# A change to a kernel

A Trainium2 kernel in raw Bass. Each change is traced through the code before it is run; then its result is given, and at the end why.

## The inputs

From the reference program:

~~~python
kernel_name = 'mk_decoder_preln_d1_seqx_r8_2d7449'
~~~

The reference program's inputs, by name, type and shape:

~~~text
x: float32 [2, 256, 512]
ctx_4096: float32 [2, 512, 512]
L0_attn_norm_w: float32 [512]
L0_attn_in_proj_w: float32 [18560, 512]
L0_attn_conv_w: float32 [10240, 4]
L0_attn_conv_b: float32 [10240]
L0_attn_dt_bias: float32 [128]
L0_attn_A_log: float32 [128]
L0_attn_Dp: float32 [128]
L0_attn_gnorm_w: float32 [8192]
L0_attn_out_proj_w: float32 [512, 8192]
L0_xattn_x1_scale: float32 [1]
L0_xattn_x1_zp: float32 [1]
L0_xattn_x2_scale: float32 [1]
L0_xattn_x2_zp: float32 [1]
L0_ffn_W_up: float32 [512, 512]
L0_ffn_gate_w: float32 [4, 512]
L0_ffn_expert_bias: float32 [4]
L0_ffn_lora_A: float32 [4, 8, 512]
L0_ffn_lora_B: float32 [4, 512, 8]
~~~

## The kernel

This version passes the check below. Parts that the changes do not touch are left out, as marked.

~~~python
from contextlib import ExitStack
import numpy as np
import concourse.bass as bass
from concourse import mybir
P = 128
D_MODEL = 512
KT = D_MODEL // P
TOK = 512
BLK = TOK // P
SEQS, SEQ = 2, 256
GROUPS = 8
PAIRS = 8
# ... lines 13 to 16 left out
WRING = 3
LEAD = 2
RING = 4
HALF = PAIRS // 2
TAPS = 4
PAD_TILES = 4
ROW = 32
# ... lines 24 to 38 left out
def decoder_program(nc, x, w_in, conv_tab, d_tab, gn_tab, nw_tab, dtb_tab, alog_tab, w_out, ctx_in,
# ... lines 40 to 43 left out
    with ExitStack() as stack:
        def sem(name):
            return stack.enter_context(nc.semaphore(name))
# ... lines 47 to 49 left out
        def put(name, shape, dt, at=None):
            size = int(np.prod(shape[1:])) * (2 if dt == BF16 else 4)
            where = top[0] if at is None else at[0]
            t = nc.alloc_sbuf_tensor_at(name, shape, dt, offset=where)
            place[name] = where
            if at is None:
                top[0] = where + (size + 31) // 32 * 32
            else:
                at[0] = where + (size + 31) // 32 * 32
            return t
        acc = put("acc", [P, BLK, D_MODEL], F32)
# ... lines 61 to 63 left out
        ones_f = put("ones_f", [P, 2], F32)
        half_f = put("half_f", [P, BLK], F32)
        ones_r = put("ones_r", [ROW + 2, P], F32R)
# ... lines 67 to 71 left out
        dt_all = put("dt_all", [P, BLK, P], F32)
        dtd_all = put("dtd_all", [P, SEQS, P], F32)
# ... lines 74 to 82 left out
        mv = put("mv", [P, BLK, 2], F32)
        var_e = put("var_e", [P, BLK], F32)
        rstd_t = put("rstd_t", [P, BLK], F32)
# ... lines 86 to 104 left out
        cacc = put("cacc", [P, 2, SEQS, SEQ], F32)
        th = put("th", [P, 2, TOK], F32)
        thg = put("thg", [P, TOK], F32)
        wo_raw = put("wo_raw", [P, 2, D_MODEL], F32)
        h_hi = put("h_hi", [P, KT, TOK], F32R)
        h_lo = put("h_lo", [P, KT, TOK], F32R)
        w_raw = put("w_raw", [P, WRING, D_MODEL], F32)
        w_hi = put("w_hi", [P, WRING, D_MODEL], F32R)
        w_lo = put("w_lo", [P, WRING, D_MODEL], F32R)
# ... lines 114 to 118 left out
        at = [place["y_hi"]]
        xt = put("xt", [P, BLK, D_MODEL], F32, at)
        hs = put("hs", [P, BLK, D_MODEL], F32, at)
        wdt_raw = put("wdt_raw", [P, D_MODEL], F32, at)
# ... lines 123 to 128 stand in the diff
        dt_h = put("dt_h", [P, TOK], F32, at)
        ac_h = put("ac_h", [P, TOK], F32, at)
        acs_h = put("acs_h", [P, TOK], F32, at)
        acs_hi = put("acs_hi", [P, TOK], F32R, at)
        acs_lo = put("acs_lo", [P, TOK], F32R, at)
        dtd_h = put("dtd_h", [P, SEQS, P], F32, at)
        one_row = put("one_row", [P, P], F32, at)
        nw = put("nw", [P, KT], F32, at)
        dtb = put("dtb", [P, 1], F32, at)
        alog = put("alog", [P, 1], F32, at)
        neg_a = put("neg_a", [P, 1], F32, at)
        ms_e = put("ms_e", [P, BLK], F32, at)
        rms = put("rms", [P, BLK], F32, at)
        both = put("both", [P, BLK], F32, at)
        assert at[0] <= top[0]
        at = [place["h_hi"]]
# ... lines 145 to 154 left out
        at = [place["hid"]]
# ... lines 156 to 158 left out
        at = [place["decay"]]
# ... lines 160 to 170 left out
        ps_p = [stack.enter_context(nc.psum_tensor(f"ps_p{i}", [P, TOK], F32)) for i in range(2)]
        ps_a = stack.enter_context(nc.psum_tensor("ps_a", [P, 2, TOK], F32))
        ps_t = stack.enter_context(nc.psum_tensor("ps_t", [P, TOK], F32))
        ps_y = stack.enter_context(nc.psum_tensor("ps_y", [P, TOK], F32))
        ps_o = stack.enter_context(nc.psum_tensor("ps_o", [P, TOK], F32))
        ps_x = stack.enter_context(nc.psum_tensor("ps_x", [P, TOK], F32))
        x_in = [sem(f"x_in{b}") for b in range(BLK)]
        tabs_in = sem("tabs_in")
# ... lines 179 to 186 left out
        pool_pre = sem("pool_pre")
        vec_pre = sem("vec_pre")
        act_pre = sem("act_pre")
        pe_pre = sem("pe_pre")
# ... lines 191 to 194 left out
        conved = sem("conved")
        conv_tanh = sem("conv_tanh")
        silu_made = sem("silu_made")
        gate_tanh = sem("gate_tanh")
        gate_made = sem("gate_made")
        conv_tab_set = sem("conv_tab_set")
# ... lines 201 to 260 left out
            return (g + (u + by) // PAIRS, (u + by) % PAIRS)
        def exists(last, u, by):
# ... lines 263 to 280 stand in the diff
            return 3 + 2 * u
        def conv_of(t):
            return t if t < 2 else 1 + t // 2
        def free_slot(g, u):
            return O_CREDIT + 2 * BLK * g - (BLK if u < HALF else 0)
        def turn_bank(k):
# ... lines 287 to 294 stand in the diff
                past(sp, w_lo_made, TILES * p + t - WRING + 1)
                sp.dma_start(w_raw[:, t % WRING, :],
                             w_in[bass.ds(TILES * p + t, 1)].rearrange("o p d -> p (o d)")
                             ).then_inc(w_in_s[t % WRING], 16)
# ... lines 299 to 309 left out
            for b in range(BLK):
                sp.dma_start(xt[:, b], x_blocks[:, b]).then_inc(x_in[b], 16)
            sp.dma_start(wdt_raw[:], w_in[TILES * GROUPS]).then_inc(wdt_in, 16)
            for dst, src in ((nw, nw_tab), (dtb, dtb_tab), (alog, alog_tab), (conv_all, conv_tab)):
                sp.dma_start(dst[:], src).then_inc(tabs_in, 16)
            for t in range(WRING):
                load_w(0, t)
# ... lines 317 to 345 stand in the diff
            def weights_ahead(g, u, i):
                p, v = following(g, u, LEAD)
                t = hid_tile(v) + i - (1 if u == 6 else 0)
                return p, t + 5
            run_steps(sp, step)
            sp.wait_ge(proj_made, TILES * GROUPS)
            sp.wait_ge(w_lo_made, TILES * GROUPS + 2)
            for s_w in range(WRING):
                sp.wait_ge(w_in_s[s_w], 16 * ((TILES * GROUPS + 4 - s_w) // WRING + 1))
# ... lines 355 to 358 left out
            sp.wait_ge(y_made, CREDIT + PAIRS * GROUPS)
            sp.dma_start(lb[:], lora_b).then_inc(ffn_in, 16)
            for b in range(BLK):
                sp.wait_ge(out_made, b + 1)
                sp.dma_start(out_blocks[:, b], acc[:, b, :]).then_inc(stored, 16)
            sp.wait_ge(stored, 16 * BLK)
        @block.gpsimd
        def _(pool):
            nc.gpsimd.memset(half_f[:], -0.5).then_inc(pool_pre, 1)
            for i, ap in enumerate((ident, ident_bf, mask_bf)):
                nc.gpsimd.memset(ap[:], 0.0).then_inc(pool_pre, 1)
            nc.gpsimd.memset(ones_f[:], 1.0).then_inc(pool_pre, 1)
            nc.gpsimd.memset(one_row[:], 1.0).then_inc(pool_pre, 1)
            pool.wait_ge(pool_pre, 6)
            for ap in (ident, ident_bf):
                nc.gpsimd.affine_select(out=ap[:], in_=ap[:], compare_op=ALU.not_equal, fill=1.0, base=0,
                                        pattern=[[-1, P]], channel_multiplier=1).then_inc(pool_pre, 1)
            nc.gpsimd.affine_select(out=mask_bf[:], in_=mask_bf[:], compare_op=ALU.is_ge, fill=MASKED,
                                    base=0, pattern=[[0, BLK], [1, P]],
                                    channel_multiplier=-1).then_inc(pool_pre, 1)
            pool.sem_inc(cdec_made, CREDIT)
            pool.sem_inc(y_lo_made, CREDIT)
            pool.wait_ge(vec_pre, V_VAR)
# ... lines 382 to 387 stand in the diff
                pool.wait_ge(e_made, PAIRS * g + u + 1)
                pool.wait_ge(y_made, CREDIT + PAIRS * g + u - 1)
                for h in range(2):
                    ins = nc.gpsimd.tensor_tensor(c_dec[:, u % 2, h], eacs[:, u % 2, h], c_cur[:], ALU.mult)
                ins.then_inc(cdec_made, 1)
            def low_part(g, u):
                pool.wait_ge(y_hi_made, PAIRS * g + u + 1)
                pool.wait_ge(o_made, free_slot(g, u))
                nc.gpsimd.tensor_tensor(y_lo[:, u, :], yg[:, u % 2, :], y_hi[:, u, :].bitcast(F32),
                                        ALU.subtract).then_inc(y_lo_made, 1)
# ... lines 398 to 401 left out
            c_decayed(0, 0)
            def step(g, u, last, first):
# ... lines 404 to 410 stand in the diff
            for i in range(2 * SEQS):
                s = slice(2 * (i % SEQS), 2 * (i % SEQS) + 2)
                pool.wait_ge(var_set, i + 1)
                nc.gpsimd.tensor_tensor(rstd_t[:, s], var_e[:, s], half_f[:, 0:2],
                                        ALU.pow).then_inc(rstd_set, 1)
        @block.scalar
# ... lines 417 to 424 stand in the diff
                act.wait_ge(w_in_s[t % WRING], 96 * p + 16 * (t // WRING + 1))
# ... lines 426 to 446 stand in the diff
                i = conv_of(t)
                act.wait_ge(conved, 3 * (CONVS * p + i) + 3)
                nc.scalar.activation(th[:, i % 2, :], cacc[:, i % 2].rearrange("c b t -> c (b t)"),
                                     ACT.Tanh).then_inc(conv_tanh, 1)
# ... lines 451 to 457 stand in the diff
                nc.scalar.activation(
                    eacs[:, u % 2], ps_a[:].rearrange("n h (b c i) -> n h b c i", b=SEQS, c=2)[:, :, :, 1, :],
                    ACT.Exp).then_inc(e_made, 1)
            def exp_decay(g, u):
# ... lines 462 to 465 left out
                for h in range(2):
                    for b in range(BLK):
                        ins = nc.scalar.activation(
                            decay[:, u % 2, h, b * P:(b + 1) * P], ps_a[:, h, b * P:(b + 1) * P], ACT.Exp,
                            bias=nacs_g[:, b, 2 * u + h:2 * u + h + 1])
                ins.then_inc(l_made, 1)
            def keep_state(g, u):
                act.wait_ge(state_made, CREDIT + PAIRS * g + u + 1)
                act.wait_ge(y_made, CREDIT + PAIRS * g + u - 1)
                nc.scalar.copy(prev[:, u % 2], ps_x[:, 0:2 * P].rearrange("n (b c) -> n b c", b=SEQS)
                               ).then_inc(prev_made, 1)
            def high_and_square(g, u):
                act.wait_ge(yg_made, PAIRS * g + u + 1)
                act.wait_ge(o_made, free_slot(g, u))
                nc.scalar.activation(y_hi[:, u, :], yg[:, u % 2, :], ACT.Copy).then_inc(y_hi_made, 1)
                act.wait_ge(ysum_made, CREDIT + PAIRS * g + u - 1)
                nc.scalar.activation(ysq[:, u % 2, :], yg[:, u % 2, :], ACT.Square).then_inc(ysq_made, 1)
            def hi_part_out(g, u):
# ... lines 484 to 487 left out
                nc.scalar.activation(wo_hi[:, u, :], wo_raw[:, u % 2, :], ACT.Copy,
                                     scale=gn_g[:, u:u + 1]).then_inc(wo_hi_made, 1)
# ... lines 490 to 496 left out
                nc.scalar.copy(c_cur[:], c_t[:].rearrange("n (b c i) -> n b c i", b=SEQS, c=2)[:, :, 1, :]
                               ).then_inc(c_copied, 1)
# ... lines 499 to 536 stand in the diff
                    exp_rows(*nxt)
                hi_part_out(g, u)
                if ahead:
                    hi_part(p, hid_tile(v) + 2 if u != 6 else 3)
                if u == 6 and not last:
                    tanh_conv(g + 1, 0)
                if near:
                    exp_decay(*nxt)
                if u == 7 and near:
                    keep_bc(nxt[0])
                high_and_square(g, u)
                if u == 6 and ahead:
                    tap(p, 1)
# ... lines 550 to 557 stand in the diff
                    hi_part(p, hid_tile(v) + 3)
# ... lines 559 to 565 stand in the diff
                if u == 5 and not last:
                    hi_part(g + 1, 2)
                    act.wait_ge(conv_tab_set, g + 2)
                    tap(g + 1, 0)
# ... lines 570 to 575 left out
            for s in range(SEQS):
                for k in range(KT):
                    act.wait_ge(n_turned, KT * s + k + 1)
                    nc.scalar.copy(n_tt[:, k, 2 * s * P:2 * (s + 1) * P],
                                   turn_bank(k)[:, 0:2 * P]).then_inc(n_kept, 1)
        @block.tensor
        def _(pe):
# ... lines 583 to 586 left out
            def three(bank, stat_hi, stat_lo, mov_hi, mov_lo, first, last):
                nc.tensor.matmul(bank, stat_hi, mov_hi, start=first, stop=False)
                nc.tensor.matmul(bank, stat_lo, mov_hi, start=False, stop=False)
# ... lines 590 to 601 stand in the diff
            for k in range(KT):
                pe.wait_ge(vec_pre, V_HLO + k)
                ins = three(ps_x[:], wdt_hi[:, k * P:(k + 1) * P], wdt_lo[:, k * P:(k + 1) * P],
                            h_hi[:, k, :], h_lo[:, k, :], k == 0, k == KT - 1)
# ... lines 606 to 612 stand in the diff
                elif t == 2:
                    past(pe, conved, 3 * (CONVS * p + 1))
                elif t == 3:
                    past(pe, conved, 3 * (CONVS * p + 2))
                elif t % 2 == 0:
                    pe.wait_ge(conved, 3 * (CONVS * p + conv_of(t)))
                else:
                    pe.wait_ge(gate_made, PAIRS * p + t // 2 - 1)
# ... lines 621 to 627 stand in the diff
                past(pe, hcd_made, PAIRS * g + u)
                if u == 0:
# ... lines 630 to 635 left out
            def spread(g, u):
                pe.wait_ge(rows_in[u % 2], 32 * HALF * g + 32 * (u // 2 + 1))
                past(pe, l_made, PAIRS * g + u)
                for h in range(2):
                    r = slice(ROW * h, ROW * h + 2)
                    ins = nc.tensor.matmul(ps_a[:, h, :], ones_r[r, :], rows[r, u % 2, :], start=True, stop=True)
                ins.then_inc(acs_spread, 1)
            def add_mask(g, u):
                pe.wait_ge(e_made, PAIRS * g + u + 1)
                for h in range(2):
                    ins = nc.tensor.matmul(ps_a[:, h, :], ident_bf[:],
                                           mask_bf[:].rearrange("j b i -> j (b i)"),
                                           start=False, stop=True, skip_group_check=True)
                ins.then_inc(acs_masked, 1)
            def states(g, u):
                pe.wait_ge(hcd_made, PAIRS * g + u + 1)
                if u == 0:
                    pe.wait_ge(cb_kept, g + 1)
                    pe.wait_ge(btok_made, g + 1)
                else:
                    pe.wait_ge(prev_made, CREDIT + PAIRS * g + u)
                if u == 1:
                    past(pe, ss_kept, g)
                for b in range(SEQS):
                    ins = nc.tensor.matmul(ps_x[:, b * P:(b + 1) * P], b_tok[:, b, :],
                                           hcd[:, u % 2, b, :], start=True, stop=True)
                ins.then_inc(state_made, 1)
# ... lines 663 to 702 left out
            def out_half(g, half, b):
                if b == 0:
                    pe.wait_ge(y_lo_made, CREDIT + PAIRS * g + HALF * (half + 1))
                    pe.wait_ge(wo_lo_made, CREDIT + PAIRS * g + HALF * (half + 1))
# ... lines 707 to 719 left out
            pe.wait_ge(vec_pre, V_ACS)
            for b in range(BLK):
                ins = nc.tensor.transpose(ps_y[:, b * P:(b + 1) * P], acs_h[:, b * P:(b + 1) * P], ident[:])
            ins.then_inc(pe_pre, 1)
# ... lines 724 to 745 stand in the diff
                    spread(*nxt)
# ... lines 747 to 753 stand in the diff
                elif near:
                    turn_hid(*nxt)
                if u == 6 and ahead:
                    project(p, 1)
                if ahead:
# ... lines 759 to 771 stand in the diff
                if u == 5 and not last:
                    project(g + 1, 0)
            run_steps(pe, step)
# ... lines 775 to 849 left out
        def _(dve):
            pre = [0]
            def mark(ins):
                ins.then_inc(vec_pre, 1)
                pre[0] += 1
                return pre[0]
# ... lines 856 to 861 left out
            for b in range(BLK):
                dve.wait_ge(vec_pre, b + 1)
                mark(nc.vector.bn_aggr(mv[:, b, :], stats[:, b, :]))
# ... lines 865 to 874 stand in the diff
            mark(nc.vector.tensor_tensor(both[:], both[:], mv[:, :, 1], ALU.mult))
            dve.wait_ge(vec_pre, pre[0])
# ... lines 877 to 890 stand in the diff
            def conv_table(p):
                past(dve, conved, 3 * CONVS * p)
                nc.vector.tensor_copy(conv_g[:], conv_all[:, bass.ds(p, 1)].rearrange(
                    "c o u k -> c (o u) k")).then_inc(conv_tab_set, 1)
                dve.wait_ge(conv_tab_set, p + 1)
            conv_table(0)
            def lo_part(p, t):
                dve.wait_ge(w_hi_made, TILES * p + t + 1)
# ... lines 899 to 956 stand in the diff
                    dst = cacc[:, i % 2, :, j:SEQ]
                    nc.vector.scalar_tensor_tensor(
                        out=dst, in0=src[:, :, 0:SEQ - j], scalar=conv_g[:, i, TAPS - 1 - j:TAPS - j],
                        in1=dst, op0=ALU.mult, op1=ALU.add).then_inc(conved, 1)
            def silu(p, t):
                i = conv_of(t)
                dve.wait_ge(conv_tanh, CONVS * p + i + 1)
                dst = hid[:, (i - 2) % RING, :] if i >= 2 else (b_t, c_t)[i][:]
                if i == 1:
                    past(dve, c_copied, p)
                nc.vector.scalar_tensor_tensor(
                    out=dst, in0=th[:, i % 2, :], scalar=1.0, in1=cacc[:, i % 2].rearrange("c b t -> c (b t)"),
                    op0=ALU.add, op1=ALU.mult).then_inc(silu_made, 1)
# ... lines 970 to 976 stand in the diff
                dve.wait_ge(y_made, CREDIT + PAIRS * g + u - 1)
                src = ps_t[:].rearrange("t (b h c) -> t b h c", b=BLK, h=2)
                heads = slice(2 * u, 2 * u + 2)
# ... lines 980 to 988 left out
            def mix(g, u):
# ... lines 990 to 993 left out
                nc.vector.tensor_tensor(m, m, cb[:].rearrange("j b i -> j (b i)").unsqueeze(1).to_broadcast(
                    [P, 2, TOK]), ALU.mult).then_inc(m_made, 1)
            def gated(g, u):
                dve.wait_ge(y_made, CREDIT + PAIRS * g + u + 1)
                nc.vector.scalar_tensor_tensor(out=y1[:], in0=hid[:, u % RING, :], scalar=d_g[:, u:u + 1],
                                               in1=ps_y[:], op0=ALU.mult, op1=ALU.add).then_inc(y1_made, 1)
# ... lines 1000 to 1004 left out
            def add_squares(g, u):
# ... lines 1006 to 1009 left out
                else:
                    dve.wait_ge(ysum_made, CREDIT + PAIRS * g + u)
                    ins = nc.vector.tensor_tensor(ysum[:], ysum[:], ysq[:, u % 2, :], ALU.add)
# ... lines 1013 to 1023 left out
            def add_out(g, b):
# ... lines 1025 to 1030 left out
                nc.vector.scalar_tensor_tensor(
                    out=acc[:, b, :], in0=o_part[:, b, :], scalar=rstd_g[:, b:b + 1],
                    in1=acc[:, b, :], op0=ALU.mult, op1=ALU.add).then_inc(o_added, 1)
            def keep_cb(g):
                dve.wait_ge(cb_made, g + 1)
                nc.vector.tensor_copy(cb[:].rearrange("j b i -> j (b i)"), ps_x[:]).then_inc(cb_kept, 1)
            def head_tables(g):
                h = bass.ds(HEADS * g, HEADS)
                nc.vector.tensor_copy(nacs_g[:], nacs_all[:, :, h])
                nc.vector.tensor_copy(dt_g[:], dt_all[:, :, h])
                nc.vector.tensor_copy(dtd_g[:], dtd_all[:, :, h]).then_inc(head_tabs, 1)
                dve.wait_ge(head_tabs, g + 1)
            def out_tables(g):
                past(dve, y1_made, PAIRS * g)
                dve.wait_ge(wo_lo_made, CREDIT + PAIRS * g)
                nc.vector.tensor_copy(d_g[:], d_all[:, bass.ds(g, 1)].rearrange("c o u -> c (o u)"))
# ... lines 1047 to 1094 stand in the diff
                    silu_gate(*nxt)
                if u == 6 and not last:
                    lo_part(g + 1, 2)
                    conv(g + 1, 0)
                if u == 0:
                    out_tables(g)
                lo_part_out(g, u)
# ... lines 1102 to 1108 stand in the diff
                elif near:
                    tokens_hid(*nxt)
                if u == 6 and not last:
# ... lines 1112 to 1118 left out
                    lo_part(p, 4)
                if ahead:
                    conv(p, hid_tile(v))
# ... lines 1122 to 1128 stand in the diff
                if last and u >= 6:
                    context_levels(u - 6)
            done = [0]
# ... lines 1132 to 1147 left out
            def scales():
                dve.wait_ge(proj_made, TILES * GROUPS)
                dve.wait_ge(w_lo_made, TILES * GROUPS + 2)
                dve.wait_ge(w_in_s[(TILES * GROUPS + 4) % WRING], 16 * ((TILES * GROUPS + 4) // WRING + 1))
# ... lines 1152 to 1259 left out
            for s in range(SEQS):
                dve.wait_ge(zm_turned, s + 1)
                nc.vector.tensor_copy(zm_t[:, 2 * s:2 * s + 2].rearrange("z b t -> z (b t)"),
                                      ps_p[1][0:LORA, 2 * s * P:2 * (s + 1) * P]).then_inc(zmt_kept, 1)
                for b in (2 * s, 2 * s + 1):
                    dve.wait_ge(f_made, b + 1)
# ... lines 1266 to 1282 stand in the diff
    from concourse.bass_utils import run_bass_kernel_spmd as run
    a = {k: np.asarray(v) for k, v in inputs.items()}
    d_inner = GROUPS * PAIRS * P
# ... lines 1286 to 1296 left out
    conv = np.concatenate([a["L0_attn_conv_w"], a["L0_attn_conv_b"][:, None]], axis=1)
# ... lines 1298 to 1329 left out
~~~

## The check

Each version is built for the chip and then run in the instruction-level simulator with its race detector on. The run must end, and the outputs must be finite and agree with the reference within bounds. A version can fail by a data race, a semaphore race, a deadlock, NaN or inf, wrong values, a read of memory that it has not written, or a refusal by the build. The simulator fills memory that was never written with NaN and refuses most reads of bytes that still belong to an earlier tile.

## Change 1, to the kernel above

~~~diff
--- before.py
+++ after.py
@@ -123,6 +123,7 @@
         wdt_hi = put("wdt_hi", [P, D_MODEL], F32R, at)
         wdt_lo = put("wdt_lo", [P, D_MODEL], F32R, at)
         dtx = put("dtx", [P, TOK], F32, at)
+        dt_abs = put("dt_abs", [P, TOK], F32, at)
         ex = put("ex", [P, TOK], F32, at)
         zz = put("zz", [P, 2, TOK], F32, at)
         poly = put("poly", [P, TOK], F32, at)
@@ -263,18 +264,14 @@
             return not last or u + by < PAIRS
         def run_steps(eng, step):
             for u in range(HALF):
-                step(0, u, False, u)
+                step(0, u, False, True)
             with eng.Fori(0, GROUPS - 1) as g:
                 for u in range(HALF, PAIRS):
-                    step(g, u, False, None)
+                    step(g, u, False, False)
                 for u in range(HALF):
-                    step(g + 1, u, False, None)
+                    step(g + 1, u, False, False)
             for u in range(HALF, PAIRS):
-                step(GROUPS - 1, u, True, None)
-        def projects(u, last, first):
-            return exists(last, u, LEAD) and (first is None or u + LEAD >= RING)
-        def finishes(u, last, first):
-            return exists(last, u, LEAD - 1) and (first is None or u - 1 + LEAD >= RING)
+                step(GROUPS - 1, u, True, False)
         def hid_tile(u):
             return 2 + 2 * u
         def gate_tile(u):
@@ -287,8 +284,13 @@
             return ps_t if k % 2 == 0 else ps_y
         def turn_bank_bf(k):
             return turn_bank(k)[:, 0:TOK // 2].bitcast(BF16)
+        def bank_of(p, t):
+            if isinstance(p, int) and p == 0 and t in (2, 3):
+                return (ps_o, ps_x)[t - 2]
+            return ps_p[t % 2]
         last_group = GROUPS - 1
         block = stack.enter_context(nc.Block())
+        h_banks = [ps_t, ps_y, ps_o, ps_a[:, 0, :]]
         @block.sync
         def _(sp):
             def load_w(p, t):
@@ -317,29 +319,27 @@
             for dst, src in ((d_all, d_tab), (gn_all, gn_tab)):
                 sp.dma_start(dst[:], src).then_inc(tabs_in, 16)
             sp.dma_start(cst[:], consts.to_broadcast([P, 8])).then_inc(tabs_in, 16)
-            load_w(0, 3)
-            load_w(0, 4)
+            for t in range(WRING, 2 + 2 * LEAD + WRING):
+                load_w(0, t)
             sp.wait_ge(vec_pre, V_ACS_SPLIT)
             for i, part in enumerate((acs_hi, acs_lo)):
                 sp.dma_start(acs_rows[i].rearrange("q h t -> (q h) t"), part[:].bitcast(F32)
                              ).then_inc(rows_out, 16)
-            load_w(0, 5)
-            load_w(0, 6)
             sp.wait_ge(rows_out, 32)
             load_rows(0, 0)
             load_rows(0, 1)
-            for t in range(2, 2 + 2 * RING):
-                load_w(0, t + 5)
             load_wo(0, 0)
             load_wo(0, 1)
+            for t in range(2 + 2 * LEAD + WRING, 2 + 2 * LEAD + 5):
+                load_w(0, t)
             def step(g, u, last, first):
                 if exists(last, u, 2):
                     load_rows(*following(g, u, 2))
-                if projects(u, last, first):
+                if exists(last, u, LEAD):
                     load_w(*weights_ahead(g, u, 0))
                 if exists(last, u, 2):
                     load_wo(*following(g, u, 2))
-                if projects(u, last, first):
+                if exists(last, u, LEAD):
                     load_w(*weights_ahead(g, u, 1))
                     if u == 5 and not last or u == 6:
                         load_w(*weights_ahead(g, u, 2))
@@ -382,6 +382,10 @@
             nc.gpsimd.tensor_tensor(rstd_t[:], var_e[:], half_f[:], ALU.pow).then_inc(pool_pre, 1)
             pool.wait_ge(vec_pre, V_MS)
             nc.gpsimd.tensor_tensor(rms[:], ms_e[:], half_f[:], ALU.pow).then_inc(pool_pre, 1)
+            for b in range(BLK):
+                pool.wait_ge(act_pre, A_HS + b)
+                nc.gpsimd.tensor_tensor(acc[:, b, :], acc[:, b, :], xt[:, b, :], ALU.add
+                                        ).then_inc(pool_pre, 1)
             def c_decayed(g, u):
                 if u == 0:
                     pool.wait_ge(c_copied, g + 1)
@@ -404,7 +408,7 @@
                 if exists(last, u, 1):
                     c_decayed(*following(g, u, 1))
                 low_part(g, u)
-                if u == 0 and first is None:
+                if u == 0 and not first:
                     norm(g - 1)
             run_steps(pool, step)
             norm(last_group)
@@ -417,8 +421,6 @@
         def _(act):
             act.sem_inc(ysq_made, CREDIT)
             act.sem_inc(prev_made, CREDIT)
-            act.wait_ge(tabs_in, 16 * 7)
-            nc.scalar.activation(neg_a[:], alog[:], ACT.Exp).then_inc(act_pre, 1)
             act.wait_ge(wdt_in, 16)
             nc.scalar.activation(wdt_hi[:], wdt_raw[:], ACT.Copy).then_inc(act_pre, 1)
             def hi_part(p, t):
@@ -426,21 +428,29 @@
                 past(act, proj_made, TILES * p + t - WRING + 1)
                 nc.scalar.activation(w_hi[:, t % WRING, :], w_raw[:, t % WRING, :],
                                      ACT.Copy).then_inc(w_hi_made, 1)
+            act.wait_ge(pool_pre, G_CONST + 2)
+            for b in range(BLK):
+                act.wait_ge(vec_pre, V_ACC + b)
+                nc.scalar.activation(hs[:, b, :], acc[:, b, :], ACT.Copy, scale=rms[:, b:b + 1]
+                                     ).then_inc(act_pre, 1)
             hi_part(0, 0)
-            hi_part(0, 1)
+            act.wait_ge(tabs_in, 16 * 7)
             for k in range(KT):
                 act.wait_ge(pe_pre, k + 1)
-                nc.scalar.activation(h_hi[:, k, :], turn_bank(k)[:], ACT.Copy,
+                nc.scalar.activation(h_hi[:, k, :], h_banks[k][:], ACT.Copy,
                                      scale=nw[:, k:k + 1]).then_inc(act_pre, 1)
-            act.wait_ge(vec_pre, V_DTX)
-            nc.scalar.activation(ex[:], dtx[:], ACT.Abs).then_inc(act_pre, 1)
-            act.wait_ge(act_pre, 7)
-            nc.scalar.activation(ex[:], ex[:], ACT.Exp, scale=-1.0).then_inc(act_pre, 1)
+            hi_part(0, 1)
+            hi_part(0, 2)
+            nc.scalar.activation(neg_a[:], alog[:], ACT.Exp).then_inc(act_pre, 1)
+            act.wait_ge(pe_pre, PE_DT)
+            nc.scalar.activation(dt_abs[:], ps_x[:], ACT.Abs, bias=dtb[:, 0:1]).then_inc(act_pre, 1)
+            act.wait_ge(act_pre, A_ABS)
+            nc.scalar.activation(ex[:], dt_abs[:], ACT.Exp, scale=-1.0).then_inc(act_pre, 1)
             def tap(p, t):
                 i = conv_of(t)
                 act.wait_ge(proj_made, TILES * p + t + 1)
                 past(act, silu_made, CONVS * p + i - 1)
-                nc.scalar.activation(cacc[:, i % 2].rearrange("c b t -> c (b t)"), ps_p[t % 2][:],
+                nc.scalar.activation(cacc[:, i % 2].rearrange("c b t -> c (b t)"), bank_of(p, t)[:],
                                      ACT.Identity, bias=conv_g[:, i, TAPS:TAPS + 1],
                                      scale=conv_g[:, i, TAPS - 1:TAPS]).then_inc(tapped, 1)
             def tanh_conv(p, t):
@@ -451,7 +461,7 @@
             def tanh_gate(p, u):
                 act.wait_ge(proj_made, TILES * p + gate_tile(u) + 1)
                 past(act, gate_made, PAIRS * p + u)
-                nc.scalar.activation(thg[:], ps_p[1][:], ACT.Tanh, scale=0.5).then_inc(gate_tanh, 1)
+                nc.scalar.activation(thg[:], bank_of(p, gate_tile(u))[:], ACT.Tanh, scale=0.5).then_inc(gate_tanh, 1)
             def exp_rows(g, u):
                 act.wait_ge(acs_spread, PAIRS * g + u + 1)
                 act.wait_ge(cdec_made, CREDIT + PAIRS * g + u - 1)
@@ -499,38 +509,36 @@
             def keep_half(g, b):
                 act.wait_ge(o_made, O_CREDIT + 2 * BLK * g + b + 1)
                 nc.scalar.copy(o_part[:, b, :], ps_o[:]).then_inc(o_kept, 1)
+            act.wait_ge(conv_tab_set, 1)
             for t in (0, 1):
-                act.wait_ge(conv_tab_set, 1)
-                hi_part(0, t + 2)
+                hi_part(0, t + WRING)
                 tap(0, t)
-                tanh_conv(0, t)
+            hi_part(0, 5)
+            tanh_gate(0, 0)
             act.wait_ge(vec_pre, V_ACS)
             for b in range(SEQS):
                 nc.scalar.activation(dtd_h[:, b, :], acs_h[:, 2 * b * P:(2 * b + 1) * P], ACT.Exp,
                                      scale=-1.0, bias=acs_h[:, (2 * b + 1) * P - 1:(2 * b + 1) * P]
                                      ).then_inc(act_pre, 1)
-            hi_part(0, 4)
-            tap(0, 2)
-            hi_part(0, 5)
-            tanh_conv(0, 2)
-            tanh_gate(0, 0)
             act.wait_ge(pe_pre, PE_ACS_T)
             nc.scalar.activation(nacs_all[:].rearrange("t b h -> t (b h)"), ps_y[:], ACT.Copy,
                                  scale=-1.0).then_inc(act_pre, 1)
+            tanh_conv(0, 0)
+            tanh_conv(0, 1)
+            tap(0, 2)
+            exp_rows(0, 0)
+            hi_part(0, 6)
+            tanh_conv(0, 2)
             keep_bc(0)
-            exp_rows(0, 0)
+            tap(0, 4)
             exp_decay(0, 0)
-            for u in range(1, RING):
-                hi_part(0, hid_tile(u) + 2)
-                tap(0, hid_tile(u))
-                hi_part(0, hid_tile(u) + 3)
-                if u == 1:
-                    keep_state(0, 0)
-                tanh_conv(0, hid_tile(u))
-                tanh_gate(0, u)
+            hi_part(0, 7)
+            tanh_conv(0, 4)
+            keep_state(0, 0)
+            tanh_gate(0, 1)
             def step(g, u, last, first):
                 near = exists(last, u, 1)
-                ahead = projects(u, last, first)
+                ahead = exists(last, u, LEAD)
                 p, v = following(g, u, LEAD)
                 nxt = following(g, u, 1)
                 if near:
@@ -550,8 +558,6 @@
                     hi_part(p, 4)
                 if ahead:
                     tap(p, hid_tile(v))
-                if near and u != 7:
-                    keep_state(*nxt)
                 if u == 6 and ahead:
                     tanh_conv(p, 1)
                 if ahead:
@@ -559,7 +565,7 @@
                     tanh_conv(p, hid_tile(v))
                 if u >= HALF:
                     keep_half(g, u - HALF)
-                if near and u == 7:
+                if near:
                     keep_state(*nxt)
                 if ahead:
                     tanh_gate(p, v)
@@ -590,12 +596,10 @@
                 return nc.tensor.matmul(bank, stat_hi, mov_lo, start=False, stop=last)
             pe.wait_ge(pool_pre, G_CONST)
             for k in range(KT):
-                if k >= 2:
-                    pe.wait_ge(vec_pre, V_HLO + k - 2)
                 for b in range(BLK):
                     if k == 0:
-                        pe.wait_ge(vec_pre, V_HS + b)
-                    ins = nc.tensor.transpose(turn_bank(k)[:, b * P:(b + 1) * P],
+                        pe.wait_ge(act_pre, A_HS + b)
+                    ins = nc.tensor.transpose(h_banks[k][:, b * P:(b + 1) * P],
                                               hs[:, b, k * P:(k + 1) * P], ident[:])
                 ins.then_inc(pe_pre, 1)
             pe.wait_ge(vec_pre, V_WDT)
@@ -606,7 +610,12 @@
             ins.then_inc(pe_pre, 1)
             def project(p, t):
                 pe.wait_ge(w_lo_made, TILES * p + t + 1)
-                if t == 0:
+                if isinstance(p, int) and p == 0 and t < 6:
+                    if t == 3:
+                        pe.wait_ge(vec_pre, V_DTX)
+                    elif t > 3:
+                        pe.wait_ge(conved, 3 * (t - 3))
+                elif t == 0:
                     past(pe, conved, 3 * CONVS * p)
                 elif t == 1:
                     past(pe, gate_made, PAIRS * p)
@@ -621,7 +630,7 @@
                 s = t % WRING
                 for k in range(KT):
                     w = slice(k * P, (k + 1) * P)
-                    ins = three(ps_p[t % 2][:], w_hi[:, s, w], w_lo[:, s, w], h_hi[:, k, :], h_lo[:, k, :],
+                    ins = three(bank_of(p, t)[:], w_hi[:, s, w], w_lo[:, s, w], h_hi[:, k, :], h_lo[:, k, :],
                                 k == 0, k == KT - 1)
                 ins.then_inc(proj_made, 1)
             def turn_hid(g, u):
@@ -724,22 +733,23 @@
             for b in range(BLK):
                 ins = nc.tensor.transpose(ps_t[:, b * P:(b + 1) * P], dt_h[:, b * P:(b + 1) * P], ident[:])
             ins.then_inc(pe_pre, 1)
+            project(0, 4)
+            spread(0, 0)
             pe.wait_ge(vec_pre, V_DTD)
+            pe.wait_ge(gate_made, 1)
             for b in range(SEQS):
                 ins = nc.tensor.transpose(ps_x[:, b * P:(b + 1) * P], dtd_h[:, b, :], ident[:])
             ins.then_inc(pe_pre, 1)
             pe.wait_ge(vec_pre, V_TOK)
+            pe.wait_ge(act_pre, A_NACS)
             group_products(0)
+            add_mask(0, 0)
             turn_hid(0, 0)
-            spread(0, 0)
-            project(0, 4)
-            add_mask(0, 0)
+            project(0, 5)
             states(0, 0)
-            for t in range(5, 2 + 2 * RING):
-                project(0, t)
             def step(g, u, last, first):
                 near = exists(last, u, 1)
-                ahead = projects(u, last, first)
+                ahead = exists(last, u, LEAD)
                 p, v = following(g, u, LEAD)
                 nxt = following(g, u, 1)
                 if near:
@@ -747,7 +757,7 @@
                 scan(g, u)
                 if near:
                     add_mask(*nxt)
-                if u == 0 and first is None:
+                if u == 0 and not first:
                     sum_squares(g - 1)
                 if u == 7 and near:
                     group_products(nxt[0])
@@ -759,13 +769,11 @@
                     project(p, hid_tile(v))
                 if u == 7 and near:
                     turn_hid(*nxt)
-                elif near:
-                    states(*nxt)
                 if u >= HALF:
                     out_half(g, 0, u - HALF)
-                elif first is None:
+                elif not first:
                     out_half(g - 1, 1, u)
-                if u == 7 and near:
+                if near:
                     states(*nxt)
                 if ahead:
                     project(p, gate_tile(v))
@@ -865,10 +873,6 @@
             dve.wait_ge(vec_pre, pre[0])
             n = mark(nc.vector.tensor_scalar_add(var_e[:], mv[:, :, 1], EPS))
             assert n == V_VAR
-            dve.wait_ge(act_pre, 2)
-            n = mark(nc.vector.tensor_tensor(wdt_lo[:], wdt_raw[:], wdt_hi[:].bitcast(F32), ALU.subtract))
-            assert n == V_WDT
-            mark(nc.vector.tensor_scalar_mul(neg_a[:], neg_a[:], -1.0))
             dve.wait_ge(pool_pre, G_CONST + 1)
             mark(nc.vector.tensor_tensor(both[:], rstd_t[:], rstd_t[:], ALU.mult))
             dve.wait_ge(vec_pre, pre[0])
@@ -877,14 +881,13 @@
             n = mark(nc.vector.tensor_scalar_add(ms_e[:], both[:], EPS))
             assert n == V_MS
             for b in range(BLK):
-                mark(nc.vector.tensor_scalar(acc[:, b, :], xt[:, b, :], mv[:, b, 0:1], rstd_t[:, b:b + 1],
-                                             ALU.subtract, ALU.mult))
-            dve.wait_ge(pool_pre, G_CONST + 2)
-            for b in range(BLK):
-                dve.wait_ge(vec_pre, V_MS + 1 + b)
-                n = mark(nc.vector.tensor_scalar(hs[:, b, :], acc[:, b, :], rms[:, b:b + 1], None, ALU.mult))
-                assert n == V_HS + b
-            n = mark(nc.vector.tensor_copy(ones_r[:], one_row[0:ROW + 2, :]))
+                n = mark(nc.vector.tensor_scalar(acc[:, b, :], xt[:, b, :], mv[:, b, 0:1],
+                                                 rstd_t[:, b:b + 1], ALU.subtract, ALU.mult))
+                assert n == V_ACC + b
+            dve.wait_ge(act_pre, A_WDT)
+            n = mark(nc.vector.tensor_tensor(wdt_lo[:], wdt_raw[:], wdt_hi[:].bitcast(F32), ALU.subtract))
+            assert n == V_WDT
+            mark(nc.vector.tensor_copy(ones_r[:], one_row[0:ROW + 2, :]))
             dve.wait_ge(tabs_in, 16 * 7)
             mark(nc.vector.tensor_scalar_mul(conv_all[:], conv_all[:], 0.5))
             dve.wait_ge(vec_pre, pre[0])
@@ -899,58 +902,21 @@
                 s = t % WRING
                 nc.vector.tensor_tensor(w_lo[:, s, :], w_raw[:, s, :], w_hi[:, s, :].bitcast(F32),
                                         ALU.subtract).then_inc(w_lo_made, 1)
-            lo_part(0, 0)
-            lo_part(0, 1)
             for k in range(KT):
-                dve.wait_ge(act_pre, 3 + k)
+                dve.wait_ge(act_pre, A_HHI + k)
                 n = mark(nc.vector.scalar_tensor_tensor(
-                    out=h_lo[:, k, :], in0=turn_bank(k)[:], scalar=nw[:, k:k + 1],
+                    out=h_lo[:, k, :], in0=h_banks[k][:], scalar=nw[:, k:k + 1],
                     in1=h_hi[:, k, :].bitcast(F32), op0=ALU.mult, op1=ALU.subtract))
                 assert n == V_HLO + k
-            dve.wait_ge(pe_pre, 5)
-            n = mark(nc.vector.tensor_scalar(dtx[:], ps_x[:], dtb[:, 0:1], None, ALU.add))
-            assert n == V_DTX
-            for b in range(SEQS):
-                mark(nc.vector.tensor_tensor(acc[:, b, :], acc[:, b, :], xt[:, b, :], ALU.add))
-            dve.wait_ge(act_pre, 8)
-            mark(nc.vector.tensor_scalar_add(poly[:], ex[:], 2.0))
-            dve.wait_ge(vec_pre, pre[0])
-            mark(nc.vector.reciprocal(zz[:, 1, :], poly[:]))
-            dve.wait_ge(vec_pre, pre[0])
-            mark(nc.vector.tensor_tensor(zz[:, 0, :], ex[:], zz[:, 1, :], ALU.mult))
-            dve.wait_ge(vec_pre, pre[0])
-            mark(nc.vector.tensor_tensor(zz[:, 1, :], zz[:, 0, :], zz[:, 0, :], ALU.mult))
-            dve.wait_ge(vec_pre, pre[0])
-            mark(nc.vector.tensor_scalar_mul(poly[:], zz[:, 1, :], 1.0 / 15))
-            for c in (13, 11, 9, 7, 5, 3):
-                dve.wait_ge(vec_pre, pre[0])
-                mark(nc.vector.scalar_tensor_tensor(out=poly[:], in0=poly[:], scalar=1.0 / c,
-                                                    in1=zz[:, 1, :], op0=ALU.add, op1=ALU.mult))
-            mark(nc.vector.tensor_scalar_max(dtx[:], dtx[:], 0.0))
-            dve.wait_ge(vec_pre, pre[0])
-            mark(nc.vector.scalar_tensor_tensor(out=poly[:], in0=poly[:], scalar=1.0, in1=zz[:, 0, :],
-                                                op0=ALU.add, op1=ALU.mult))
-            dve.wait_ge(vec_pre, pre[0])
-            mark(nc.vector.scalar_tensor_tensor(out=dt_h[:], in0=poly[:], scalar=2.0, in1=dtx[:],
-                                                op0=ALU.mult, op1=ALU.add))
-            dve.wait_ge(vec_pre, pre[0])
-            mark(nc.vector.tensor_scalar(ac_h[:], dt_h[:], neg_a[:, 0:1], None, ALU.mult))
-            dve.wait_ge(vec_pre, pre[0])
-            for b in range(BLK):
-                t = slice(b * P, (b + 1) * P)
-                n = mark(nc.vector.tensor_tensor_scan(acs_h[:, t], one_row[:], ac_h[:, t], 0.0,
-                                                      ALU.mult, ALU.add))
-            assert n == V_ACS, n
-            dve.wait_ge(vec_pre, pre[0])
-            mark(nc.vector.tensor_copy(acs_hi[:], acs_h[:]))
-            dve.wait_ge(vec_pre, pre[0])
-            n = mark(nc.vector.tensor_tensor(acs_lo[:], acs_h[:], acs_hi[:].bitcast(F32), ALU.subtract))
-            assert n == V_ACS_SPLIT, n
+            for t in range(WRING):
+                lo_part(0, t)
+            dve.wait_ge(act_pre, A_NEG)
+            mark(nc.vector.tensor_scalar_mul(neg_a[:], neg_a[:], -1.0))
             def conv(p, t):
                 i = conv_of(t)
                 c = CONVS * p + i
                 dve.wait_ge(tapped, c + 1)
-                src = ps_p[t % 2][:].rearrange("c (b t) -> c b t", b=SEQS)
+                src = bank_of(p, t)[:].rearrange("c (b t) -> c b t", b=SEQS)
                 for j in range(1, TAPS):
                     if j > 1:
                         dve.wait_ge(conved, 3 * c + j - 1)
@@ -970,7 +936,7 @@
             def silu_gate(p, u):
                 dve.wait_ge(gate_tanh, PAIRS * p + u + 1)
                 nc.vector.scalar_tensor_tensor(out=gate[:, u % RING, :], in0=thg[:], scalar=1.0,
-                                               in1=ps_p[1][:], op0=ALU.add,
+                                               in1=bank_of(p, gate_tile(u))[:], op0=ALU.add,
                                                op1=ALU.mult).then_inc(gate_made, 1)
             def tokens_hid(g, u):
                 dve.wait_ge(hid_turned, PAIRS * g + u + 1)
@@ -1047,48 +1013,80 @@
                 nc.vector.tensor_copy(gn_g[:], gn_all[:, bass.ds(g, 1)].rearrange("c o u -> c (o u)")
                                       ).then_inc(out_tab_set, 1)
                 dve.wait_ge(out_tab_set, g + 1)
-            for t in (0, 1):
-                lo_part(0, t + 2)
-                conv(0, t)
-                silu(0, t)
+            dve.wait_ge(act_pre, A_ABS)
+            n = mark(nc.vector.tensor_scalar(dtx[:], ps_x[:], dtb[:, 0:1], 0.0, ALU.add, ALU.max))
+            assert n == V_DTX
+            dve.wait_ge(act_pre, A_EX)
+            mark(nc.vector.tensor_scalar_add(poly[:], ex[:], 2.0))
+            dve.wait_ge(vec_pre, pre[0])
+            mark(nc.vector.reciprocal(zz[:, 1, :], poly[:]))
+            lo_part(0, 3)
+            dve.wait_ge(vec_pre, pre[0])
+            mark(nc.vector.tensor_tensor(zz[:, 0, :], ex[:], zz[:, 1, :], ALU.mult))
+            dve.wait_ge(vec_pre, pre[0])
+            mark(nc.vector.tensor_tensor(zz[:, 1, :], zz[:, 0, :], zz[:, 0, :], ALU.mult))
+            dve.wait_ge(vec_pre, pre[0])
+            mark(nc.vector.tensor_scalar_mul(poly[:], zz[:, 1, :], 1.0 / 13))
             lo_part(0, 4)
-            dve.wait_ge(act_pre, 10)
+            for c in (11, 9, 7, 5, 3):
+                dve.wait_ge(vec_pre, pre[0])
+                mark(nc.vector.scalar_tensor_tensor(out=poly[:], in0=poly[:], scalar=1.0 / c,
+                                                    in1=zz[:, 1, :], op0=ALU.add, op1=ALU.mult))
+            lo_part(0, 5)
+            dve.wait_ge(vec_pre, pre[0])
+            mark(nc.vector.scalar_tensor_tensor(out=poly[:], in0=poly[:], scalar=1.0, in1=zz[:, 0, :],
+                                                op0=ALU.add, op1=ALU.mult))
+            silu_gate(0, 0)
+            dve.wait_ge(vec_pre, pre[0])
+            mark(nc.vector.scalar_tensor_tensor(out=dt_h[:], in0=poly[:], scalar=2.0, in1=dtx[:],
+                                                op0=ALU.mult, op1=ALU.add))
+            dve.wait_ge(vec_pre, pre[0])
+            mark(nc.vector.tensor_scalar(ac_h[:], dt_h[:], neg_a[:, 0:1], None, ALU.mult))
+            dve.wait_ge(vec_pre, pre[0])
+            for b in range(BLK):
+                t = slice(b * P, (b + 1) * P)
+                n = mark(nc.vector.tensor_tensor_scan(acs_h[:, t], one_row[:], ac_h[:, t], 0.0,
+                                                      ALU.mult, ALU.add))
+            assert n == V_ACS, n
+            dve.wait_ge(vec_pre, pre[0])
+            mark(nc.vector.tensor_copy(acs_hi[:], acs_h[:]))
+            dve.wait_ge(vec_pre, pre[0])
+            n = mark(nc.vector.tensor_tensor(acs_lo[:], acs_h[:], acs_hi[:].bitcast(F32), ALU.subtract))
+            assert n == V_ACS_SPLIT, n
+            conv(0, 0)
+            conv(0, 1)
+            silu(0, 0)
+            dve.wait_ge(pe_pre, PE_DT_T)
+            mark(nc.vector.tensor_copy(dt_all[:].rearrange("t b h -> t (b h)"), ps_t[:]))
+            silu(0, 1)
+            dve.wait_ge(act_pre, A_DTD)
             n = mark(nc.vector.tensor_tensor(
                 dtd_h[:], dtd_h[:], dt_h[:].rearrange("h (b c t) -> h b c t", b=SEQS, c=2)[:, :, 0, :],
                 ALU.mult))
             assert n == V_DTD, n
             conv(0, 2)
-            lo_part(0, 5)
+            dve.wait_ge(pe_pre, PE_DTD_T)
+            n = mark(nc.vector.tensor_copy(dtd_all[:].rearrange("t b h -> t (b h)"), ps_x[:, 0:2 * P]))
+            assert n == V_TOK, n
+            dve.wait_ge(act_pre, A_NACS)
+            dve.wait_ge(vec_pre, V_TOK)
+            head_tables(0)
             silu(0, 2)
-            dve.wait_ge(pe_pre, 7)
-            mark(nc.vector.tensor_copy(dt_all[:].rearrange("t b h -> t (b h)"), ps_t[:]))
-            dve.wait_ge(pe_pre, 8)
-            mark(nc.vector.tensor_copy(dtd_all[:].rearrange("t b h -> t (b h)"), ps_x[:, 0:2 * P]))
-            dve.wait_ge(act_pre, 11)
-            dve.wait_ge(vec_pre, pre[0])
-            n = mark(nc.vector.tensor_copy(ones_f[:, 1:2], ones_f[:, 0:1]))
-            assert n == V_TOK, n
-            head_tables(0)
-            silu_gate(0, 0)
             keep_cb(0)
+            lo_part(0, 6)
             tokens_hid(0, 0)
             mix(0, 0)
-            for b in range(SEQS, BLK):
-                mark(nc.vector.tensor_tensor(acc[:, b, :], acc[:, b, :], xt[:, b, :], ALU.add))
-            for u in range(1, RING):
-                lo_part(0, hid_tile(u) + 2)
-                conv(0, hid_tile(u))
-                lo_part(0, hid_tile(u) + 3)
-                silu(0, hid_tile(u))
-                silu_gate(0, u)
+            conv(0, 4)
+            lo_part(0, 7)
+            dve.wait_ge(pool_pre, G_RES)
             def step(g, u, last, first):
                 near = exists(last, u, 1)
-                ahead = projects(u, last, first)
+                ahead = exists(last, u, LEAD)
                 p, v = following(g, u, LEAD)
                 nxt = following(g, u, 1)
                 if u == 7 and near:
                     head_tables(nxt[0])
-                if finishes(u, last, first):
+                if exists(last, u, LEAD - 1):
                     if u == 7:
                         silu(nxt[0], 1)
                     silu(nxt[0], hid_tile(nxt[1]))
@@ -1102,7 +1100,7 @@
                 if ahead:
                     lo_part(p, hid_tile(v) + 2 if u != 6 else 3)
                 gated(g, u)
-                if u == 0 and first is None:
+                if u == 0 and not first:
                     keep_squares(g - 1)
                 if u == 7 and near:
                     keep_cb(nxt[0])
@@ -1122,7 +1120,7 @@
                 add_squares(g, u)
                 if ahead:
                     lo_part(p, hid_tile(v) + 3)
-                if u < HALF and first is None:
+                if u < HALF and not first:
                     add_out(g - 1, u)
                 if u == 5 and not last:
                     conv_table(g + 1)
@@ -1266,17 +1264,29 @@
                     nc.vector.tensor_tensor(acc[:, b, :], acc[:, b, :], f_banks[b][:], ALU.add
                                             ).then_inc(out_made, 1)
 G_CONST = 9
+G_RES = G_CONST + 2 + BLK
+A_WDT = 1
+A_HS = A_WDT + 1
+A_HHI = A_HS + BLK
+A_NEG = A_HHI + KT
+A_ABS = A_NEG + 1
+A_EX = A_ABS + 1
+A_DTD = A_EX + SEQS
+A_NACS = A_DTD + 1
 V_VAR = 2 * BLK + 1
-V_WDT = V_VAR + 1
-V_MS = V_WDT + 4
-V_HS = V_MS + BLK + 1
-V_HLO = V_HS + BLK + 2
-V_DTX = V_HLO + KT
-V_ACS = V_DTX + 2 + 5 + 6 + 4 + BLK
+V_MS = V_VAR + 3
+V_ACC = V_MS + 1
+V_WDT = V_ACC + BLK
+V_HLO = V_WDT + 3
+V_DTX = V_HLO + KT + 1
+V_ACS = V_DTX + 5 + 5 + 3 + BLK
 V_ACS_SPLIT = V_ACS + 2
-V_DTD = V_ACS_SPLIT + 1
-V_TOK = V_DTD + 3
-PE_ACS_T = 6
+V_DTD = V_ACS_SPLIT + 2
+V_TOK = V_DTD + 1
+PE_DT = KT + 1
+PE_ACS_T = PE_DT + 1
+PE_DT_T = PE_ACS_T + 1
+PE_DTD_T = PE_DT_T + 1
 C_COL = 9 + 2 * SEQS + SEQS
 def kernel(**inputs):
     import concourse.bacc as bacc
~~~

### Trace

1. The diff, hunk by hunk.
- New `dt_abs` [P,TOK] F32 (2 KiB) in the overlay that starts at `y_hi`; everything after it there moves 2 KiB up.
- `first` becomes a bool; `projects`/`finishes` become `exists`.
- `bank_of`: tiles 2 and 3 of group 0 go to `ps_o` and `ps_x`. `h_banks` = ps_t, ps_y, ps_o, ps_a[:,0].
- SP: tiles 3..8 before the `V_ACS_SPLIT` wait, 9 and 10 after the `load_wo` calls.
- Pool: four `acc += xt`, on `pool_pre`.
- ACT: makes `hs`, `dt_abs`, `ex`; the prologue is reordered with two pairs of lead; `keep_state` moves after `keep_half`.
- PE: reordered prologue, new waits in `project`, `states` after `out_half`.
- DVE: reordered prologue, series starting at 1/13, marker copy removed, new constants.

2. Counts on `vec_pre`. V_VAR = 9. The old constants give V_WDT 10, neg_a 11, then three marks to V_MS 14, so the half-hidden stretch holds three marks; now V_MS = 12. acc is 13..16 (V_ACC 13), wdt_lo 17 = V_WDT, ones_r 18, conv_all 19, h_lo 20..23 (V_HLO 20), neg_a 24, dtx 25 = V_DTX. Then poly 26, reciprocal 27, zz 28 and 29, poly 30, five loop trips to 35, poly 36, dt_h 37, ac_h 38, scans 39..42 = 25+5+5+3+4. acs_hi 43, acs_lo 44, dt_all 45, dtd_h 46 = V_DTD, dtd_all 47 = V_TOK. All agree.

3. `act_pre`: wdt_hi 1, hs 2..5, h_hi 6..9, neg_a 10, dt_abs 11, ex 12, dtd_h 13 and 14 = A_DTD, nacs 15. `pe_pre`: h turns 1..4, dt projection 5, acs turn 6, dt turn 7, dtd turn 8. `pool_pre`: 9 constants, rstd 10, rms 11, residuals 12..15 = G_RES. All agree.

4. Does Pool overwrite `acc` before ACT has read it? Pool waits `A_HS + b` = 2+b, which is the completion of hs block b; ACT had waited `V_ACC + b`. Block 3: act_pre 5. Closed. Both operands are in SBUF, legal on GpSimd. The later in-place `add_out` on DVE comes after `dve.wait_ge(pool_pre, G_RES)`. The first write over xt is `y_hi`, by ACT after `yg_made`, which DVE's `gated` work precedes, itself after G_RES. Closed.

5. Shifted overlay. It now totals 8+8+2+4+2+2+2+4+2+2+2+2+4+1+0.5 = 45.5 KiB plus small columns. The sizes between `y_hi` and `top[0]` stand in left-out lines, so the bound cannot be formed; y_hi and y_lo by their eight-slot indexing are 16 KiB each, and wo_hi is also indexed over eight slots. Who could write over shifted tables? The users in step 0 are ACT and Pool after the prologue. acs_hi/acs_lo are read by DMAs whose `rows_out` 32 precedes rows_in, spread and exp_rows. dt_h is last read by PE turn 7 and by dtd_h (46), both before V_TOK. neg_a and dtb are read before that too. Closed for contents.

6. The h banks. PE turns k=0..3 no longer wait for readers since the four banks are distinct. ACT reads `h_banks[k]` after pe_pre k+1; DVE after `A_HHI + k`. The two engines never hold one bank together. PE rewrites ps_o, ps_y, ps_t and ps_a only after waiting V_HLO+3 in the dt projection. Closed. The Trainium skill's PSUM page makes any two engines in one bank and quadrant a collision, so the same test applies to ps_x: ACT Abs waits 5, DVE dtx waits A_ABS, and `project(0,3)` waits V_DTX. Closed.

7. Bank reuse by tiles. `project(0,4)` into ps_p[0] waits conved 3 (conv 0 done, after its tap). `project(0,5)` into ps_p[1] waits 6 (conv 1). Tile 6 in step 0 takes the `t % 2 == 0` branch: conved 3*4 = 12, so tile 4 has been read. Tile 7 waits gate_made 2, so gate 1 from ps_p[1] has been read. The dtd turn into ps_x waits `gate_made` 1, after tile 3 has been consumed. ps_y is guarded by A_NACS and ps_t by V_TOK before `group_products`. Tile 2 in ps_o is read by conv(0,2) long before `out_half` at u=4. Closed. For the later groups p is a loop value or t is at least 6, so `bank_of` gives ps_p throughout.

8. Could SP block the rows? `load_w(0,8)` waits w_lo_made 6 ahead of the `V_ACS_SPLIT` wait. DVE issues lo_part 0..5 before the scans, and lo_part(0,5) needs hi_part(0,5), which needs proj_made 3. PE reaches tile 2 with w_lo_made 3. Tile 3 needs w_lo_made 4 and V_DTX; lo_part(0,3) follows dtx on DVE. The positions of projects 0..3 are in left-out lines; the printed ones fit them being before `V_ACS`. ACT's tanh_gate(0,0) waits proj_made 4, which then arrives; DVE's silu_gate follows. No cycle.

9. Rest of the prologue.
- ACT: dtd exps after V_ACS, nacs after pe_pre 6, tanh_conv 0 and 1 after conved 3 and 6, tap(0,2) after silu_made 1, exp_rows after spread.
- PE: tile 4, spread (rows_in), dtd turn after V_DTD. DVE reaches V_DTD after silu(0,0), dt_all (pe_pre 7), silu(0,1) and A_DTD; all of them are issued by ACT before exp_rows.
- DVE: conv(0,2) needs tapped 3, issued before exp_rows. Then pe_pre 8, head_tables, silu(0,2) on conv_tanh 3.
- PE add_mask needs e_made 1; turn_hid needs silu(0,2); states needs tokens and btok. ACT exp_decay feeds `mix(0,0)`; tap(0,4) waits proj_made 5 and silu_made 2. conv(0,4) brings conved to 12 for tanh_conv(0,4); lo_part(0,7) follows hi_part(0,7), which waits proj_made 5. keep_state then needs states, tanh_gate(0,1) needs proj_made 6. No cycle.

10. Hand-over to step 0. Tiles 0..5 projected, hi/lo parts 0..7 made, loads 0..10 issued. Step 0 has v=2: load 6+5 = 11 and 12, hi_part 8 and 9, tap 6, project 6 and 7, silu tile 4, gate 1. Every sequence continues with no gap or repeat. Load 9 needs w_lo_made 7 and load 10 needs 8, which DVE makes in the prologue. A middle trip, u=6: v=0 of the next group, t = 2-1 = 1, load 6, with a third load; unchanged, as are the tail totals.

11. `states` after `out_half`. Does ACT `keep_half`, now ahead of `keep_state`, wait on something after states? Its o_made comes from out_half in the same step, issued before states on PE. At u=4, out_half waits y_lo and wo_lo through u=3, made in step 3. tanh_gate needs the gate projection, after states on PE, and follows keep_state on ACT. This is the u=7 order applied everywhere; the printed waits hold at u=0 and u=4 as well. Closed.

12. Values. relu(x+dtb) plus 2·atanh(e/(e+2)), with z at most 1/3: the dropped term is 2·z^15/15, about 1e-8. `dt_abs` equals |x+dtb|, separate from dtx. The removed `ones_f` copy only rewrote 1.0. neg_a is made on ACT before A_NEG and negated once on DVE; ac_h waits for it. Closed.

13. Forecast. No fault was found. The riskiest new access is Pool's in-place `acc` update, closed by `pool.wait_ge(act_pre, A_HS + b)` and the G_RES wait; next is tile 3 in ps_x, closed by V_DTX and `gate_made` 1. What remains open is the unseen overlay bound and unseen waits in left-out lines. The expectation is a pass.

Verdict before the run: it passes the check (chance of passing: 88 in 100).

### Result

The version passed the check.

## Why change 1 passed

A near version failed with a data race:

~~~text
PsumBankConflict: PSUM bank conflict (core 0): Activation READ(ps_x) and the earlier DVE READ(ps_x) both use PSUM bank 7, partitions 0-31, and nothing orders them: the earlier instruction is DVE instruction #29 and engine Activation is only synchronized with DVE instructions through #24.
[cut]
~~~

From that version to this one:

~~~diff
--- before.py
+++ after.py
@@ -614,5 +614,4 @@
                     if t == 3:
                         pe.wait_ge(vec_pre, V_DTX)
-                        pe.wait_ge(act_pre, A_ABS)
                     elif t > 3:
                         pe.wait_ge(conved, 3 * (t - 3))
@@ -1015,5 +1014,5 @@
                                       ).then_inc(out_tab_set, 1)
                 dve.wait_ge(out_tab_set, g + 1)
-            dve.wait_ge(pe_pre, PE_DT)
+            dve.wait_ge(act_pre, A_ABS)
             n = mark(nc.vector.tensor_scalar(dtx[:], ps_x[:], dtb[:, 0:1], 0.0, ALU.add, ALU.max))
             assert n == V_DTX
~~~

The easiest place to break was `ps_x` after the dt projection. Two engines read that bank: ACT in `nc.scalar.activation(dt_abs[:], ps_x[:], ACT.Abs, bias=dtb[:, 0:1])` and DVE in the `dtx` instruction.

The line `dve.wait_ge(act_pre, A_ABS)` keeps them apart. A_ABS is 11, the increment that Abs posts on completion. The near version had `dve.wait_ge(pe_pre, PE_DT)` there, so both readers were released by the same PE event. Its message reports the result: Activation READ(ps_x) against DVE READ(ps_x), bank 7, unordered. The DVE instruction #29 is likely the `dtx` one, since the differing wait stands in front of it.

The rule is in the message and in the Trainium skill's PSUM page: two engines in one bank and quadrant collide, reads against reads included. On a chip that is error 1004 and mostly wrong data for the readers (not run here).

The near version's extra PE wait on A_ABS ordered only the later matmul into `ps_x`. It became redundant, because V_DTX (25) now implies that Abs is complete.

The trace in hindsight. The forecast was right. Step 6 decided it: it applied the read-against-read rule to `ps_x` and closed it with "DVE dtx waits A_ABS", the very line in which the near version differs. Recounting V_DTX 25, V_ACS 42, V_TOK 47, A_NACS 15 and G_RES 15 gives the trace's values.

One wording in step 9 is false: "all of them are issued by ACT before exp_rows". The wait for pe_pre 7 is met by a PE transpose of `dt_h`, placed before `project(0, 4)`; the order still has no cycle.

Step 5 left the overlay bound open and step 8 the places of projects 0 to 3, both on left-out lines; the pass settles both for the build and the simulator.

To carry over. When a prologue reorder gives one PSUM bank two reading engines, check that one reader waits for the other's completion and not only for the matmul that filled the bank; a later writer's wait on both does not order the two reads.
